# Adaptive-modulation products for the gates and MLP features moved to the vector engine and spread over the attention hooks, with a reordered first-batch input loop and a new PSUM bank order

A Trainium2 kernel in Tile, reviewed for correctness before it was run.

## The reference

~~~python
import numpy as np
import jax
import jax.numpy as jnp
def _softmax(x, axis=-1):
    return jax.nn.softmax(x, axis=axis)
def _gelu(x):
    return jax.nn.gelu(x, approximate=True)
def _silu(x):
    return jax.nn.silu(x)
def _sigmoid(x):
    return jax.nn.sigmoid(x)
def _layernorm(x, axis=-1, eps=1e-05):
    m = jnp.mean(x, axis=axis, keepdims=True)
    v = jnp.var(x, axis=axis, keepdims=True)
    return (x - m) / jnp.sqrt(v + eps)
def _scatter_add(tgt, idx, src, axis=0):
    return tgt.at[idx].add(src)
def _segment_sum(src, seg, n):
    return jax.ops.segment_sum(src, seg, n)
kernel_name = 'mk_cond_seq_d1_seqx_r2_beb6f3'
def setup_inputs(seed: int=0):
    np.random.seed(seed)
    _w = jnp.asarray
    def _rec_inputs():
        import jax
        import jax.numpy as jnp
        _rk = jax.random.key(seed)
        x = 1.648e-05 + 1 * jax.random.normal(jax.random.fold_in(_rk, 1), (2, 2048, 576), jnp.float32)
        _lenS = 2048 - jax.random.randint(jax.random.fold_in(_rk, 7), (2,), 0, max(1, 2048 // 4) + 1, jnp.int32)
        _lenS2 = 2048 - jax.random.randint(jax.random.fold_in(_rk, 8), (2,), 0, max(1, 2048 // 4) + 1, jnp.int32)
        cond_1152 = 0.00914911 + 1.00357 * jax.random.normal(jax.random.fold_in(_rk, 11), (2, 576), jnp.float32)
        return (x, cond_1152)
    x, cond_1152 = _rec_inputs()
    def _L0_cond_setup():
        import jax, jax.numpy as jnp
        import numpy as np
        HID = 576
        HEADS = 16
        HD = HID // HEADS
        MLP = int(HID * 4.0)
        def _ln(x, eps, gamma=None, beta=None):
            mu = jnp.mean(x, axis=-1, keepdims=True)
            var = jnp.mean(jnp.square(x - mu), axis=-1, keepdims=True)
            y = (x - mu) / jnp.sqrt(var + eps)
            if gamma is not None:
                y = y * gamma + beta
            return y
        key = jax.random.key(seed)
        ks = jax.random.split(key, 12)
        B, N, C = (8, 512, HID)
        s = lambda k, *sh: jax.random.normal(k, sh, dtype=jnp.float32) * 0.02
        return {'x': jax.random.normal(ks[0], (B, N, C), dtype=jnp.float32), 'c': jax.random.normal(ks[1], (B, C), dtype=jnp.float32), 'w_qkv': s(ks[2], C, 3 * C), 'b_qkv': jnp.zeros((3 * C,), jnp.float32), 'w_proj': s(ks[3], C, C), 'b_proj': jnp.zeros((C,), jnp.float32), 'qn_g': jnp.ones((HD,), jnp.float32), 'qn_b': jnp.zeros((HD,), jnp.float32), 'kn_g': jnp.ones((HD,), jnp.float32), 'kn_b': jnp.zeros((HD,), jnp.float32), 'w1': s(ks[4], C, MLP), 'b1': jnp.zeros((MLP,), jnp.float32), 'w2': s(ks[5], MLP, C), 'b2': jnp.zeros((C,), jnp.float32), 'w_ada': s(ks[6], C, 6 * C), 'b_ada': jnp.zeros((6 * C,), jnp.float32)}
    _L0_cond_all = _L0_cond_setup()
    _L0_cond_in = {k: v for k, v in _L0_cond_all.items() if k in ('w_qkv', 'b_qkv', 'w_proj', 'b_proj', 'qn_g', 'qn_b', 'kn_g', 'kn_b', 'w1', 'b1', 'w2', 'b2', 'w_ada', 'b_ada')}
    del _L0_cond_all
    return {'x': x, 'cond_1152': cond_1152, 'L0_cond_w_qkv': _L0_cond_in['w_qkv'], 'L0_cond_b_qkv': _L0_cond_in['b_qkv'], 'L0_cond_w_proj': _L0_cond_in['w_proj'], 'L0_cond_b_proj': _L0_cond_in['b_proj'], 'L0_cond_qn_g': _L0_cond_in['qn_g'], 'L0_cond_qn_b': _L0_cond_in['qn_b'], 'L0_cond_kn_g': _L0_cond_in['kn_g'], 'L0_cond_kn_b': _L0_cond_in['kn_b'], 'L0_cond_w1': _L0_cond_in['w1'], 'L0_cond_b1': _L0_cond_in['b1'], 'L0_cond_w2': _L0_cond_in['w2'], 'L0_cond_b2': _L0_cond_in['b2'], 'L0_cond_w_ada': _L0_cond_in['w_ada'], 'L0_cond_b_ada': _L0_cond_in['b_ada']}
def reference(x, cond_1152, L0_cond_w_qkv, L0_cond_b_qkv, L0_cond_w_proj, L0_cond_b_proj, L0_cond_qn_g, L0_cond_qn_b, L0_cond_kn_g, L0_cond_kn_b, L0_cond_w1, L0_cond_b1, L0_cond_w2, L0_cond_b2, L0_cond_w_ada, L0_cond_b_ada):
    import jax
    import jax.numpy as jnp
    def _L0_cond_ref(x, c, w_qkv, b_qkv, w_proj, b_proj, qn_g, qn_b, kn_g, kn_b, w1, b1, w2, b2, w_ada, b_ada):
        import jax, jax.numpy as jnp
        import numpy as np
        HID = 576
        HEADS = 16
        HD = HID // HEADS
        MLP = int(HID * 4.0)
        def _ln(x, eps, gamma=None, beta=None):
            mu = jnp.mean(x, axis=-1, keepdims=True)
            var = jnp.mean(jnp.square(x - mu), axis=-1, keepdims=True)
            y = (x - mu) / jnp.sqrt(var + eps)
            if gamma is not None:
                y = y * gamma + beta
            return y
        B, N, C = x.shape
        H, hd = (HEADS, HD)
        scale = hd ** (-0.5)
        mod = jax.nn.silu(c) @ w_ada + b_ada
        sh_msa, sc_msa, g_msa, sh_mlp, sc_mlp, g_mlp = jnp.split(mod, 6, axis=1)
        xn = _ln(x, 1e-06)
        xn = xn * (1 + sc_msa[:, None, :]) + sh_msa[:, None, :]
        qkv = (xn @ w_qkv + b_qkv).reshape(B, N, 3, H, hd)
        q, k, v = (qkv[:, :, 0], qkv[:, :, 1], qkv[:, :, 2])
        q = _ln(q, 1e-05, qn_g, qn_b)
        k = _ln(k, 1e-05, kn_g, kn_b)
        attn = jnp.einsum('bqhd,bkhd->bhqk', q, k) * scale
        attn = jax.nn.softmax(attn, axis=-1)
        o = jnp.einsum('bhqk,bkhd->bqhd', attn, v).reshape(B, N, C)
        o = o @ w_proj + b_proj
        x = x + g_msa[:, None, :] * o
        xn2 = _ln(x, 1e-06)
        xn2 = xn2 * (1 + sc_mlp[:, None, :]) + sh_mlp[:, None, :]
        h = jax.nn.gelu(xn2 @ w1 + b1, approximate=False)
        m = h @ w2 + b2
        x = x + g_mlp[:, None, :] * m
        return x
    x = _L0_cond_ref(x, cond_1152, L0_cond_w_qkv, L0_cond_b_qkv, L0_cond_w_proj, L0_cond_b_proj, L0_cond_qn_g, L0_cond_qn_b, L0_cond_kn_g, L0_cond_kn_b, L0_cond_w1, L0_cond_b1, L0_cond_w2, L0_cond_b2, L0_cond_w_ada, L0_cond_b_ada)
    return x
~~~

## The kernel before

This version passed the check below.

Parts that the change does not touch are left out, as marked.

~~~python
from contextlib import ExitStack, contextmanager
import concourse.bass as bass
import concourse.tile as tile
from concourse import mybir
from concourse.masks import make_identity
from concourse._compat import with_exitstack
F32 = mybir.dt.float32
F32R = mybir.dt.float32r
I32 = mybir.dt.int32
AF = mybir.ActivationFunctionType
ALU = mybir.AluOpType
AX = mybir.AxisListType
PSUM = bass.MemoryType.PSUM
P = 128
BOUND = 32.0
FULL = 4
NKC = FULL + 1
DIMS = 32
@with_exitstack
def dit_block(
    ctx: ExitStack,
    tc: tile.TileContext,
# ... lines 23 to 40 left out
):
    nc = tc.nc
    B, N, C = x.shape
    MLP = w1.shape[1]
    HD = qn_g.shape[0]
    H = C // HD
    NT = N // P
    NPAIR = H // 2
    HALF = C // 2
    BLK = 512
    NBLK = N // BLK
    TPB = BLK // P
    NF = MLP // P
    HV = HD + 1
    NQK = 2 * C // P
    SCALE = HD**-0.5
    const = ctx.enter_context(tc.tile_pool(name="const", bufs=1))
    dram = ctx.enter_context(tc.tile_pool(name="dram", bufs=1, space=bass.MemoryType.DRAM))
    psum = {}
    @contextmanager
    def psum_pools():
        with (
            tc.tile_pool(name="ps_s", bufs=3, space=PSUM) as psum["s"],
            tc.tile_pool(name="ps_a", bufs=1, space=PSUM) as psum["a"],
# ... lines 65 to 67 left out
    def s_tile():
        if "next" in turns:
            turns["next"] = (turns["next"] - 1) % 4
            return psum["s"].tile([P, 2, 512], F32, tag=f"s{turns['next']}", name="s")
        return psum["s"].tile([P, 2, 512], F32, tag="s", name="s")
    def bank():
        if "ring" in turns:
            turns["ring"] = (turns["ring"] + 1) % 8
            tag = f"b{turns['order'][turns['ring']]}"
            return psum["b"].tile([P, 512], F32, tag=tag, name="b")
        return psum["b"].tile([P, 512], F32, tag="b", name="b") if "b" in psum else s_tile()[:, 0, :]
    def acc_tile():
        return psum["a"].tile([P, 512], F32, tag="acc", name="acc")
    def opened(name, bufs=1, side="left"):
        stack = ExitStack()
        pool = stack.enter_context(tc.tile_pool(name=name, bufs=bufs, side=side, reuse_waits="tile"))
        return pool, stack.close
    def opened_psum(**bufs):
        stack = ExitStack()
        for n, count in bufs.items():
            psum[n] = stack.enter_context(
                tc.tile_pool(name=f"ps_{n}", bufs=count, space=PSUM, reuse_waits="tile")
            )
        def close():
            stack.close()
            for n in bufs:
# ... lines 94 to 101 left out
    ident = const.tile([P, P], F32, name="ident")
    make_identity(nc, ident)
    eps6 = const.tile([P, 1], F32, name="eps6")
    nc.gpsimd.memset(eps6, 1e-6)
    eps5 = const.tile([P, 1], F32, name="eps5")
    nc.gpsimd.memset(eps5, 1e-5)
    small_sb = const.tile([1, 1], I32, name="small_sb")
    vector_in_order = tc.manual_schedule(engines={mybir.EngineType.DVE, mybir.EngineType.PE})
    vector_in_order.__enter__()
    with tc.tile_pool(name="bound", bufs=1, side="right") as bound:
        gb = bound.tile([1, 2, 2, HD], F32, name="gb")
# ... lines 113 to 115 left out
        neg = bound.tile([1, 2, 2, HD], F32, name="neg")
        nc.vector.tensor_scalar_mul(neg, gb, -1.0)
        nc.vector.tensor_tensor(neg, neg, gb, ALU.max)
        most = bound.tile([1, 2, 2], F32, name="most")
        nc.vector.tensor_reduce(most, neg, AX.X, ALU.max)
        length = bound.tile([1, 2], F32, name="length")
        nc.vector.tensor_reduce(length, most, AX.X, ALU.add)
        product = bound.tile([1, 1], F32, name="product")
        nc.vector.tensor_tensor(product, length[:, 0:1], length[:, 1:2], ALU.mult)
        nc.vector.tensor_scalar(small_sb, product, BOUND / (HD * SCALE), None, ALU.is_le)
    mod = const.tile([P, 4, NKC, B], F32, name="mod")
    gate_dram = dram.tile([4, B, C], F32, name="gate_dram")
    sil = const.tile([P, NKC, 32], F32, name="sil")
    PART = 320
    def gate_rows(pool, which, b):
        g = pool.tile([P, C], F32, name=f"gate_{which}_{b}")
        nc.sync.dma_start(out=g, in_=gate_dram[which, b, :].partition_broadcast(P))
        return g
    def ada_weights(pool, pair):
        was = [pool.tile([P, NKC, C], F32, name="wa") for _ in pair]
# ... lines 136 to 144 left out
        return was
    def ada_step(ps, was, k, i, first, last):
        kk = P if k < FULL else 64
        for a in range(2):
# ... lines 149 to 155 left out
            )
    def ada_rows(was):
        ps = bank()[:, :PART]
        for k in range(NKC):
            for i in range(2):
                ada_step(ps, was, k, i, 0, FULL)
        return ps
    def kept_busy(count):
        for _ in range(count):
            nc.tensor.transpose(psum["idle"], ident, ident)
    def ada_rows_as_they_come(was, between):
        ps = bank()[:, :PART]
        for i in range(2):
# ... lines 169 to 175 left out
        return ps
    def row_parts(pair):
        for c in range(4):
            i, a = divmod(c, 2)
            n = 256 if a == 0 else PART
            yield i, slice(32 * c, 32 * c + B), slice(256 * a, 256 * a + n), slice(0, n)
    def feature_biases(pool, pair, queue):
        bb = pool.tile([P, PART], F32, name="fb", bufs=1)
# ... lines 184 to 188 left out
    def feature_rows(pool, was, bb, ps=None):
        nc.vector.tensor_scalar_add(bb[0:64, :], bb[0:64, :], 1.0)
        ps = ps if ps is not None else ada_rows(was)
        rows = pool.tile([P, 384], F32, name="rows", bufs=1)
        nc.vector.tensor_tensor(rows[:, :PART], ps, bb, ALU.add)
        nc.vector.tensor_tensor(rows[:, PART:], ps[:, 256:PART], bb[:, 256:PART], ALU.add)
        return rows
    def features(rows, whichs):
        tp = bank()[:, :384].rearrange("p (s r) -> p s r", s=3)
        for s in range(3):
# ... lines 199 to 204 left out
    def gate_biases(pool, pair, bias_ins):
        bb = pool.tile([P, 384], F32, name="rows", bufs=1)[:, :PART]
        pb = pool.tile([P, PART], F32, name="pb", bufs=1)
        nc.gpsimd.memset(bb, 0.0)
        nc.gpsimd.memset(pb, 0.0)
        for i, r, f, n in row_parts(pair):
            b_j = b_ada[pair[i] * C : (pair[i] + 1) * C]
            nc.sync.dma_start(out=bb[r, n], in_=b_j[f].partition_broadcast(B))
            nc.sync.dma_start(out=pb[r, n], in_=bias_ins[i][f].partition_broadcast(B))
        return bb, pb
    def gates(was, rows, pair, whichs):
        bb, pb = rows
        ps = ada_rows(was)
        nc.vector.tensor_tensor(bb, ps, bb, ALU.add)
        nc.vector.tensor_tensor(pb, bb, pb, ALU.mult)
        for i, r, f, n in row_parts(pair):
            nc.sync.dma_start(out=gate_dram[whichs[i], :, f], in_=bb[r, n])
            nc.sync.dma_start(out=gate_dram[whichs[i] + 1, :, f], in_=pb[r, n])
    GATES = ((2, 5), (0, 2), (b_proj, b2))
    LATER = ((4, 3), (3, 2))
    gb_rows = const.tile([P, 2, 2], F32, name="gb_rows")
    gb_at = const.tile([P, 2, 2, 2], F32, name="gb_at")
    x_first = const.tile([P, C + 64], F32, name="x_first")
    def rows_measured(pool, xt):
        return rows_rooted(pool, rows_taken_in(pool, xt))
    def rows_taken_in(pool, xt):
        st = pool.tile([P, 2, 6], F32, name="st", bufs=2)
        for a in range(2):
            nc.vector.bn_stats(st[:, a, :], xt[:, a * HALF : (a + 1) * HALF])
        mv = pool.tile([P, 2], F32, name="mv", bufs=2)
        nc.vector.bn_aggr(mv, st.rearrange("p a s -> p (a s)"))
        std = pool.tile([P, 1], F32, name="std", bufs=2)
        nc.scalar.activation(std, mv[:, 1:2], AF.Sqrt, bias=eps6)
        return mv, std
    def rows_rooted(pool, measures):
        mv, std = measures
        rstd = pool.tile([P, 1], F32, name="rstd", bufs=2)
        nc.vector.reciprocal(rstd, std)
        return mv[:, 0:1], rstd
    def rows_normed(pool, xt, repeated=True, mv=None):
        mean, rstd = rows_rooted(pool, mv) if mv is not None else rows_measured(pool, xt)
        nc.vector.tensor_scalar(xt[:, :C], xt[:, :C], mean, rstd, ALU.subtract, ALU.mult)
# ... lines 247 to 249 left out
    with psum_pools(), tc.tile_pool(name="ada", bufs=2) as ada:
        raw = ada.tile([P, NKC, B], F32, name="raw")
# ... lines 252 to 281 left out
    def gains_by_partition():
        for n, g_in, b_in in (("k", kn_g, kn_b), ("q", qn_g, qn_b)):
            gt = const.tile([P, 1], F32, name=f"gain_{n}")
            bt = const.tile([P, 1], F32, name=f"bias_{n}")
# ... lines 286 to 291 left out
    b1_sb = const.tile([P, NF], F32, name="b1_sb")
    nc.gpsimd.dma_start(out=b1_sb, in_=b1_t)
    x1_dram = dram.tile([B, N, C], F32, name="x1_dram")
    def row_norm(pool, xt):
        st = pool.tile([P, 2, 6], F32, name="st")
        for a in range(2):
            nc.vector.bn_stats(st[:, a, :], xt[:, a * HALF : (a + 1) * HALF])
        mv = pool.tile([P, 2], F32, name="mv")
        nc.vector.bn_aggr(mv, st.rearrange("p a s -> p (a s)"))
        std = pool.tile([P, 1], F32, name="std")
        nc.scalar.activation(std, mv[:, 1:2], AF.Sqrt, bias=eps6)
        rstd = pool.tile([P, 1], F32, name="rstd")
        nc.vector.reciprocal(rstd, std)
        xn = pool.tile([P, C + 64], F32, name="xn")
        nc.vector.tensor_scalar(xn[:, :C], xt, mv[:, 0:1], rstd, ALU.subtract, ALU.mult)
        nc.vector.tensor_copy(xn[:, C:], xn[:, 512:576])
        return xn[:, :512], xn[:, 512:]
    def transposed(src, tail, apart=False):
        ps = s_tile()
        t4, t1 = ps[:, 0, :], (s_tile() if apart else ps)[:, 1, :]
# ... lines 312 to 314 left out
        return t4, t1
    def modulated(dst, src, which, b, apart=False):
        t4, t1 = transposed(*src, apart)
        for k in range(NKC):
# ... lines 319 to 325 left out
    def part_tiles(pool, cols, **bufs):
        return (
            pool.tile([P, FULL, cols], F32, name="xnt", **bufs),
            pool.tile([P, 2, cols], F32R, name="xnt4", **bufs),
            pool.tile([P, P], F32, name="tail", bufs=2),
# ... lines 331 to 338 left out
    def modulated_parts(dst, cols, t4, t1, which, b):
        for k in range(FULL):
            nc.scalar.activation(dst[0][:, k, cols], t4[:, k * P : (k + 1) * P], AF.Identity, **affine(which, k, b))
        last_modulated(dst, cols, t1, which, b)
    def weight_parts(dst, src, steps=(0, 1)):
        if 0 in steps:
            nc.scalar.copy(dst[0:64], src)
# ... lines 346 to 367 left out
    def attention_inputs(b, qk, vt, vv):
        with tc.tile_pool(name=f"a1_{b}", bufs=1) as a1, tc.tile_pool(name=f"a2_{b}", bufs=3) as a2:
            wq = a1.tile([P, NKC, 3 * C], F32, name="wq")
            bq = a1.tile([P, 3 * C], F32, name="bq")
# ... lines 372 to 376 left out
            def normed(t):
                xt = a2.tile([P, C], F32, name="xt")
                nc.sync.dma_start(out=xt, in_=x[b, t * P : (t + 1) * P, :])
                xnt = a2.tile([P, NKC, P], F32, name="xnt")
# ... lines 381 to 402 left out
            def head_norm(t):
                both = qk[:, :, t, :].rearrange("p w (h d) -> p w h d", d=HD)
                sums = a2.tile([P, 2, H], F32, name="sums")
# ... lines 406 to 410 left out
                sq = a2.tile([P, 2, H, HD], F32, name="sq", bufs=2)
                nc.scalar.activation(sq.rearrange("p w h d -> p w (h d)"), qk[:, :, t, :], AF.Square)
                var = a2.tile([P, 2, H], F32, name="var")
                nc.vector.tensor_reduce(var, sq, AX.X, ALU.add)
                nc.scalar.activation(var, var, AF.Sqrt, bias=eps5, scale=1.0 / HD)
                inv = a2.tile([P, 2, H], F32, name="inv")
# ... lines 417 to 426 left out
    def attention(b, qk, vt):
        with tc.tile_pool(name=f"b1_{b}", bufs=1) as b1p, tc.tile_pool(name=f"b2_{b}", bufs=2) as b2p:
            stage = {}
            for n in ("k", "q", "m"):
                for i in range(2):
                    st = b1p.tile([P, TPB, 2, 64], F32, name=f"stage_{n}{i}")
# ... lines 433 to 435 left out
                    stage[n, i] = st
            def by_feature(n, p, blk, dst, g):
                st = stage[n, blk % 2]
                src = qk[:, 1 if n == "k" else 0, blk * TPB : (blk + 1) * TPB, p * 2 * HD : (p + 1) * 2 * HD]
# ... lines 440 to 449 left out
            def prepare(p, i):
                if i < NBLK:
                    if i == 0:
                        kts[p] = b2p.tile([P, N], F32, name="kt", bufs=3)
                    by_feature("k", p, i, kts[p][:, i * BLK : (i + 1) * BLK], "k")
                else:
                    qt = b2p.tile([P, BLK], F32, name="qt", bufs=5)
                    by_feature("q", p, i - NBLK, qt, "q")
                    qts[p, i - NBLK] = qt
            def largest(p, step):
                t, kq = divmod(step, NBLK)
                blk, i = divmod(t, TPB)
                if i == 0 and kq == 0:
                    maxima[p, blk] = b2p.tile([P, TPB, 2, NBLK], F32, name="mx", bufs=6)
# ... lines 464 to 474 left out
            def shifted_q(p, qb):
# ... lines 476 to 479 left out
                qt = b2p.tile([P, BLK], F32, name="qs")
                by_feature("m", p, qb, qt, "q")
                return qt
            def scores(p, qt, kc):
# ... lines 484 to 489 left out
                pt = b2p.tile([P, 2, BLK], F32, name="pt", bufs=3)
                nc.scalar.activation(pt, ps, AF.Exp, scale=SCALE)
                return pt
            def values(p, acc, pt, kc):
                for h in range(2):
                    v0 = (kc * H + 2 * p + h) * HV
# ... lines 496 to 502 left out
            def finish(p, qb, acc):
                ot = b2p.tile([P, BLK], F32, name="ot")
# ... lines 505 to 509 left out
                inv = b2p.tile([P, TPB, 2], F32, name="inv")
# ... lines 511 to 545 left out
    def projection(b, qk):
        with tc.tile_pool(name=f"c1_{b}", bufs=1) as c1, tc.tile_pool(name=f"c2_{b}", bufs=3) as c2:
            wp = c1.tile([P, NKC, C], F32, name="wp")
            load_rows(wp, w_proj)
            g1, gb1 = gate_rows(c1, 0, b), gate_rows(c1, 1, b)
            def by_feature(t):
                ott = c2.tile([P, NKC, P], F32, name="ott")
                tail = c2.tile([P, 2, 64], F32, name="tail")
# ... lines 554 to 561 left out
            for t in range(NT):
                xt = c2.tile([P, C], F32, name="xt")
# ... lines 564 to 573 left out
                x1 = c2.tile([P, C], F32, name="x1")
# ... lines 575 to 578 left out
    def block_of_any():
        gains_by_partition()
        with tc.tile_pool(name="ada_later", bufs=2) as ada:
# ... lines 582 to 584 left out
        with tc.tile_pool(name="qkv", bufs=1) as qkvp:
            for b in range(B):
                qk = qkvp.tile([P, 2, NT, C], F32, name="qk")
                vt = qkvp.tile([P, NT * H * HV + 64 - HV], F32, name="vt")
# ... lines 589 to 592 left out
        with tc.tile_pool(name="m1", bufs=1) as m1, tc.tile_pool(name="m2", bufs=2) as m2:
            w1_sb = m1.tile([P, NKC, MLP], F32, name="w1_sb")
# ... lines 595 to 597 left out
            w2_sb = m1.tile([P, NF, C], F32, name="w2_sb")
# ... lines 599 to 604 left out
            ht = m1.tile([P, NF, BLK], F32, name="ht")
            g2 = [gate_rows(m1, 2, b) for b in range(B)]
            gb2 = [gate_rows(m1, 3, b) for b in range(B)]
            def block_inputs(n):
                b, blk = divmod(n, NBLK)
                x1 = m2.tile([P, TPB, C], F32, name="x1")
# ... lines 611 to 614 left out
                xnt = m2.tile([P, NKC, BLK], F32, name="xnt")
# ... lines 616 to 621 left out
            for n in range(B * NBLK):
# ... lines 623 to 637 left out
                for i in range(TPB):
# ... lines 639 to 648 left out
                    y = m2.tile([P, C], F32, name="y")
# ... lines 650 to 652 left out
                    nc.gpsimd.dma_start(out=out[b, t0 : t0 + P, :], in_=y)
    def head_rows(first, count=HD):
        at = first
        while at < first + count:
# ... lines 657 to 659 left out
    def block_of_small():
        xs = {}
        def token_tiles(count, width=C, squares=1):
            pool, close = opened("xs", side="right")
            more = [pool.tile([P, width], F32, name=f"xt{i}") for i in range(count - 1)]
# ... lines 665 to 668 left out
        def outs_opened():
            outs, close = opened("outs", side="right")
            held["qo"] = outs.tile([P, NKC, N], F32, name="qo")
            held["spare"] = outs.tile([P, 11, C], F32, name="spare")
# ... lines 673 to 676 left out
        vt = kv.tile([P, NT * H * HV + 64 - HV], F32, name="vt")
        vv = vt[:, 0 : NT * H * HV].rearrange("p (t h e) -> p t h e", t=NT, h=H)
        km = [kv.tile([P, N // 2], F32, name="km0"), None]
        qm = [kv.tile([P, BLK], F32, name="qm0"), None]
        ke = [kv.tile([P, N // 2], F32, name=f"ke{i}") for i in range(2)]
        qe = [kv.tile([P, BLK], F32, name=f"qe{i}") for i in range(2)]
        for t in (*ke, *qe):
            nc.gpsimd.memset(t, 0.0)
        high = kv.tile([P, BLK], F32R, name="high")
        ended = kv.tile([P, BLK], F32, name="ended")
        met = kv.tile([1, 1], F32, name="met")
        def not_sooner(there):
            nc.vector.tensor_copy(met, there[0:1, 0:1])
        low_k, low_q, sign_k, sign_q = (kv.tile([P, 1], F32, name=f"part{i}") for i in range(4))
# ... lines 691 to 697 left out
        den_dram = dram.tile([B, NPAIR, NBLK, 2, BLK], F32, name="den_dram")
        qk_rows = {}
        def rows_taken(queue, main, ends, halves, first, src, dst):
            rest = HD - DIMS
            for c in halves:
# ... lines 703 to 710 left out
        def rows_chosen(work):
            at = {i: work.tile([P, P], F32, name=f"sel{i}") for i in range(2)}
# ... lines 713 to 757 left out
        def take_k_block(t0, t1):
            c, k0 = divmod(t0 * P, N // 2)
            dst, rows = slice(k0, k0 + (t1 - t0) * P), slice(64 * c, 64 * c + 64)
            rows_taken(nc.sync, km[0], ke[0], (c,), C, lambda c: slice(t0 * P, t1 * P), dst)
            def made(by_act=True):
                if not by_act:
                    scaled(km[0][rows, dst], km[0][rows, dst], rows, 1)
# ... lines 765 to 800 left out
        def centred(part, queue=None):
            heads = part.rearrange("p k (h d) -> p k h d", d=HD)
            n = heads.shape[1] * heads.shape[2]
            sums = xs["pool"].tile([P, FULL * H // 2], F32, name="sums", bufs=2)[: part.shape[0], :n]
# ... lines 805 to 813 left out
        def block_sums(wq, sums, w):
            def block(k, a):
                return wq[:, 2 * k : 2 * k + 2, :].rearrange("p k (w a f) -> p k w a f", w=3, a=2)[:, :, :, a, :]
            for i, (one, other) in enumerate((
# ... lines 818 to 823 left out
        def weight_tiles():
            pool, close = opened("wq")
            wq = pool.tile([P, FULL, 3 * C], F32, name="wq")
            wq4 = pool.tile([P, 3 * C], F32R, name="wq4")
            bq = pool.tile([P, 3 * C], F32, name="bq")
            return pool, (wq, wq4, bq), close
        def first_weights(then):
            pool, (wq, wq4, bq), close = weight_tiles()
            raw = pool.tile([64, 3 * C], F32, name="raw_rows")
# ... lines 833 to 848 left out
            def made(w, halves_of=(0, 1)):
                for a in halves_of:
                    centred(wq[:, :, w * C + a * HALF : w * C + (a + 1) * HALF], nc.gpsimd)
            def ends_made(w, steps=(0, 1)):
                part = slice(w * C, (w + 1) * C)
                if w < 2:
                    centred(raw[:, part].unsqueeze(1), nc.vector)
                weight_parts(wq4[:, part], raw[:, part], steps)
            sums = pool.tile([P, 4, 2, 3, HALF], F32, name="weight_sums")
            wq4_less = pool.tile([P, 3, HALF], F32R, name="wq4_less")
# ... lines 859 to 867 left out
            by_head = pool.tile([2 * H, HD], F32, name="by_head")
            nc.gpsimd.dma_start(out=by_head, in_=b_qkv[0 : 2 * C].rearrange("(h d) -> h d", d=HD))
            def bias_made():
                mean = pool.tile([2 * H, 1], F32, name="mean")
# ... lines 872 to 874 left out
                saved["bq"] = dram.tile([2 * C], F32, name="bq_kept")
# ... lines 876 to 880 left out
            saved["wq4"] = dram.tile([6, P, HALF], F32, name="wq4_kept")
# ... lines 882 to 886 left out
            saved["less"] = dram.tile([3, P, HALF], F32, name="less_kept")
# ... lines 888 to 891 left out
        def kept_weights():
# ... lines 893 to 905 left out
            return (wq, wq4, bq), close, None
        def tile_loaded(src, queue):
            xt = xs["tiles"].pop(0)
            xs["tiles"].append(xt)
# ... lines 910 to 913 left out
        SQ = 32
# ... lines 915 to 917 left out
        def row_begun(xt):
            mv, std = rows_taken_in(xs["pool"], xt)
            mean = xs["pool"].tile([P, 1], F32, name="of_row", bufs=4)
# ... lines 921 to 923 left out
        def row_scaled(xt, std):
            rstd = xs["pool"].tile([P, 1], F32, name="of_row", bufs=4)
            nc.vector.reciprocal(rstd, std)
            nc.scalar.activation(xt[:, :C], xt[:, :C], AF.Copy, scale=rstd)
        def squares_turned(xt, queue, squares=None):
            if squares is None:
                squares = xs["pool"].tile([P, C], F32, name="squares", bufs=xs["squares"])
            nc.vector.transpose(squares, xt[:, :C])
            xs["count"] = xs.get("count", 0) + 1
            turned = dram.tile([C, P], F32, name=f"turned{xs['count']}")
# ... lines 934 to 938 left out
            return turned
        def turned_loaded(dst, cols, turned, queue):
            full, parts, _ = dst
            queue.dma_start(out=full[:, :, cols], in_=turned[0:512, :].rearrange("(k p) n -> p k n", p=P))
            for r0 in (0, 64):
                queue.dma_start(out=parts[r0 : r0 + 64, 1, cols].bitcast(F32), in_=turned[512:576, :])
        def turned_modulated(dst, cols, which, b):
# ... lines 946 to 949 left out
            last_modulated(dst, cols, parts[:, 1, cols].bitcast(F32), which, b)
        def input_loaded(turned, queue, pool=None):
            xnt = part_tiles(pool, P, bufs=1) if pool else part_tiles(xs["pool"], P, bufs=3)
            turned_loaded(xnt, slice(0, P), turned, queue)
# ... lines 954 to 966 left out
        def inputs(b, weights, making, work, xnts, turned, loaded):
            wq, wq4, bq = weights
            both, squares, taken = {}, {}, []
            def squared(t, w0=0, w1=2):
                if squares.get("t") != (t, w0):
                    squares.update(t=(t, w0), sq=work.tile([P, 2 * C], F32, name="sq", bufs=1))
                part = slice(w0 * C, w1 * C)
                nc.scalar.activation(squares["sq"][:, part], both[t][:, part], AF.Square)
            def head_scale(t, w0=0, w1=2, meanwhile=()):
                n, part = (w1 - w0) * H, slice(w0 * C, w1 * C)
                var = work.tile([P, 2 * H], F32, name="var", bufs=2)[:, :n]
# ... lines 978 to 983 left out
                inv = work.tile([P, 2 * H], F32, name="inv", bufs=2)[:, :n]
# ... lines 985 to 987 left out
            qk_rows["dram"] = dram.tile([2 * C, N], F32, name=f"qk{b}")
# ... lines 989 to 993 left out
            def turned_tile():
                return work.tile([P, 2 * C], F32, name="turned_qk", bufs=2)
            def by_feature(t):
                turned_qk = turned_tile()
                nc.vector.transpose(turned_qk, both[t])
                for w in range(2):
                    part = turned_qk[:, w * C : (w + 1) * C].rearrange("p (k j) -> p k j", j=SQ)
                    at = slice(t % 2 * SQ, (t % 2 + 1) * SQ)
                    for g in range(P // SQ):
                        dst = by_square[t, g] if w else in_turn[t // 2][g][:, :, at]
                        nc.sync.dma_start(out=dst, in_=part[g * SQ : (g + 1) * SQ])
            def product(w, t, ps=None, steps=(0, 1)):
                ps = ps or s_tile()
                full, parts, _ = xnts[t]
# ... lines 1008 to 1018 left out
            def biased(w, ps, t):
                bias = halves(bq[:, w * C : (w + 1) * C])
                if w < 2:
                    if b == 0 and t not in both:
                        both[t] = work.tile([P, 2, C], F32, name="pair", bufs=3).rearrange("p t f -> p (t f)")
                    rows = both[w, t] if b else both[t][:, w * C : (w + 1) * C]
                    nc.vector.tensor_tensor(halves(rows), ps[:, :, :HALF], bias, ALU.add)
                else:
# ... lines 1027 to 1032 left out
                    )
            def asked(t):
                if t < NT:
                    loaded[t] = tile_loaded(x[b, t * P : (t + 1) * P, :], nc.gpsimd)
# ... lines 1037 to 1039 left out
            def bias_asked():
                rows, first = (work.tile([P, HALF], F32, name="one", bufs=2)[0:12, :] for _ in range(2))
# ... lines 1042 to 1053 left out
                spread = work.tile([P, HALF], F32R, name="bias_spread")
                ones = work.tile([P, 6, P], F32R, name="ones")
# ... lines 1056 to 1071 left out
            def single_tile():
                return work.tile([P, HALF], F32, name="one", bufs=2)
# ... lines 1074 to 1130 left out
            def token_sums(t0):
                a, c = xnts[t0][0], xnts[t0 + 1][0]
                more = work.tile([P, 3, 2, P], F32, name="more", bufs=2)
# ... lines 1134 to 1138 left out
                return more
            def features_begun(t):
                if t < NT and t not in xnts:
                    xnts[t] = input_loaded(turned.pop(t), nc.gpsimd, work if t % 4 == 3 else None)
            def pair_opened(w, t0):
                pairs[w] = work.tile([P, 2, C], F32, name="pair", bufs=4 if b else 3)
                both.update({(w, t0 + t): pairs[w][:, t, :] for t in range(2)})
            def flat(w):
                return pairs[w].rearrange("p t f -> p (t f)")
            def finishing(w, t0):
# ... lines 1149 to 1151 left out
                def squares_made():
                    held_["sq"] = work.tile([P, 2 * C], F32, name="sq", bufs=1)
                    nc.scalar.activation(held_["sq"], pair, AF.Square)
                def summed_up():
                    var = held_["var"] = work.tile([P, n], F32, name="var", bufs=2)
# ... lines 1157 to 1159 left out
                def divided():
                    inv = work.tile([P, n], F32, name="inv", bufs=2)
# ... lines 1162 to 1198 left out
            def second_batch():
                sums = work.tile([P, 4, 2, 3, HALF], F32, name="weight_sums")
                less = work.tile([P, 3, HALF], F32R, name="wq4_less")
# ... lines 1202 to 1230 left out
                return in_pairs(2, [qt], (sums, less, spread, ones), more)
            def in_pairs(begin, rest, fixed, more, beside=lambda t0, place: None, later=()):
                for t0 in range(begin, NT, 2):
                    last = t0 == NT - 2
# ... lines 1235 to 1338 left out
            measured = {}
            def row_measured(t):
                if t < NT:
                    measured[t] = row_begun(loaded[t])
            def row_divided(t):
                if t < NT:
                    row_scaled(loaded[t], measured.pop(t))
            def row_turned(t, queue=nc.sync):
                if t < NT:
                    turned[t] = squares_turned(loaded.pop(t), queue)
# ... lines 1349 to 1381 left out
            biased(1, k, 2)
            by_feature(0)
            row_divided(6)
            head_scale(1)
            features_begun(5)
            input_modulated(b, xnts[4])
            squared(2)
            row_turned(6)
            spread, ones = bias_rows(*bias)
            ends_apart(0, single_tile())
            for t in range(3, first):
                features_begun(t + 3)
                q = product(0, t)
                k = product(1, t)
                if t + 1 < first:
                    row_measured(t + 4)
                biased(0, q, t)
                if t + 1 < first:
                    by_feature(t - 2)
                    row_divided(t + 4)
                else:
                    input_modulated(b, xnts[t + 2])
                    more = token_sums(first)
                head_scale(t - 1, meanwhile=[lambda: biased(1, k, t)])
                if t + 1 < first:
                    ends_apart(t - 2, single_tile())
                    input_modulated(b, xnts[t + 2])
                else:
                    row_measured(t + 4)
                    by_feature(t - 2)
                    row_divided(t + 4)
                squared(t)
                row_turned(t + 4)
                v = product(2, t)
                biased(2, v, t)
                if t + 1 < first:
                    sums_made(2 * (t - 3))
                    ends_less(t - 3)
            by_feature(first - 2)
            return in_pairs(first, [], (sums, less, spread, ones), more, beside, [first + 3])
        NG = NT // 4
        def attend(b, pool, hooks, key_rows):
            def scores(p, qb, g):
                i, j = p % 2, qb % 2
                pts = []
                for k0 in (2 * g * P, (2 * g + 1) * P):
                    keys = slice(k0, k0 + P)
                    banks = [bank() for _ in range(4)]
                    for k, q, first in (
                        (km[i], qm[j], True),
# ... lines 1432 to 1436 left out
                    for c in range(2):
                        pt = pool.tile([P, 2, BLK], F32, name="pt", bufs=5)
# ... lines 1439 to 1455 left out
            def finish(p, qb, ot, den=None):
                if den is None:
                    den = pool.tile([P, BLK], F32, name="den")
# ... lines 1459 to 1476 left out
            for p, qb, g in [*steps, (None, None, None)]:
# ... lines 1478 to 1486 left out
                if behind is not None:
# ... lines 1488 to 1490 left out
                    if bg == 0:
                        last = (bp, bqb) == (NPAIR - 1, NBLK - 1)
                        ot = spare[9][:, :BLK] if last else pool.tile([P, BLK], F32, name="ot", bufs=2)
# ... lines 1494 to 1513 left out
        def output_weights(b):
            pool, close = opened("wp", side="right")
            wp = pool.tile([P, FULL, C], F32, name="wp")
            wp4 = pool.tile([P, 1, HALF], F32, name="wp4")
# ... lines 1518 to 1520 left out
        def paired_weights(b):
            pool, close = opened("wp", side="right")
            wp = pool.tile([P, FULL, C], F32, name="wp")
            wp4 = pool.tile([P, 1, HALF], F32, name="wp4")
            less = pool.tile([64, HALF], F32, name="wp4_less")
            sums = pool.tile([P, 3, 2, HALF], F32, name="wp_sums")
# ... lines 1527 to 1561 left out
        def outputs_in_pairs(b, weights, first_sums, scratch, behind):
# ... lines 1563 to 1582 left out
            def seven(t0, more):
# ... lines 1584 to 1617 left out
                return out
            def summed(t0, pair):
                for t in (t0, t0 + 1):
                    x1 = x1s.pop(t)
# ... lines 1622 to 1646 left out
        def rows_ahead(src, count, places):
            mv = xs["pool"].tile([P, NT, 2], F32, name="mvs", bufs=1)
            rstd = xs["pool"].tile([P, NT], F32, name="rstds", bufs=1)
# ... lines 1650 to 1653 left out
            def measure(t, at=None):
                at = rows(t) if at is None else at
                st = xs["pool"].tile([P, 2, 6], F32, name="st", bufs=2)
# ... lines 1657 to 1678 left out
        def outputs(b, weights, between, scratch, turned_of=lambda t: None):
# ... lines 1680 to 1685 left out
            def evicted(ts):
                for t in ts:
                    product = pool.tile([P, C], F32, name="product", bufs=2)
# ... lines 1689 to 1745 left out
        for b in range(B):
# ... lines 1747 to 1756 left out
            close_work()
            turns.clear()
            close_outs = outs_opened()
            att, close_att = opened("att")
            close_psum()
            close_psum = opened_psum(b=1)
            for i in range(8):
                psum["b"].tile([P, 512], F32, tag=f"b{i}", name="b")
            turns["ring"] = 7
            turns["order"] = ((4, 1, 0, 5, 7, 2, 6, 3), (0, 1, 6, 7, 5, 2, 4, 3))[b]
            km[1] = att.tile([P, N // 2], F32, name="km1")
            qm[1] = att.tile([P, BLK], F32, name="qm1")
            opening = {"making": []}
            def ada_opened():
                opening["ada"], opening["close"] = opened("ada_later", 2, side="right")
                opening["was"] = ada_weights(opening["ada"], GATES[0])
                opening["gates"] = gate_biases(opening["ada"], GATES[0], GATES[2])
            def ada_gates():
                gates(opening["was"], opening["gates"], *GATES[:2])
                opening["was"] = ada_weights(opening["ada"], LATER[0])
                opening["biases"] = feature_biases(opening["ada"], LATER[0], nc.sync)
            def ada_feature_rows():
                opening["rows"] = feature_rows(opening["ada"], opening["was"], opening["biases"])
            def ada_features():
                features(opening["rows"], LATER[1])
                opening["close"]()
            def output_opened():
                if b + 1 < B:
                    *opening["wp"], making = paired_weights(b)
                    opening["making"] += making
                else:
                    opening["wp"] = output_weights(b)
            hooks = {
                (4, 0, 1): output_opened,
            }
# ... lines 1792 to 1799 left out
            def turned_early(t):
                opening["turned"][t] = turn(t)
            def also(block, g, do):
                at = (*divmod(block, NBLK), g)
                before = hooks.get(at)
                hooks[at] = (lambda: (before(), do())[0]) if before else do
            if b + 1 == B:
                for t in range(TPB + 1):
                    also(2 + t, 0, lambda t=t: load(t))
                    also(4 + t, 1, lambda t=t: turned_early(t))
            else:
                hooks |= {
                    (0, 2, 1): ada_opened,
                    (1, 0, 2): ada_gates,
                    (2, 0, 2): ada_feature_rows,
                    (2, 0, 3): ada_features,
                }
                for t in range(NT):
                    also(3 + t // 2, t % 2, lambda t=t: load(t))
                    also(4 + t // 2, 1 + t % 2, lambda t=t: measure(t))
                    also(14 + t, 0, lambda t=t: load(t))
                    also(14 + t, 1, lambda t=t: turned_early(t))
                also(13, 0, root)
                for i in range(7):
                    also(20 + i, 2, lambda i=i: (opening["making"][i](), None)[1])
                first_sums = held["spare"][:, 6:8, :].rearrange("p a f -> p (a f)")[:, 0 : 6 * P]
                first_sums = first_sums.rearrange("p (i k c) -> p i k c", i=3, k=2)
# ... lines 1827 to 1841 left out
            if b + 1 < B:
                for i in range(4):
                    psum["s"].tile([P, 2, 512], F32, tag=f"s{i}", name="s")
# ... lines 1845 to 1864 left out
        HF = NF // 2
        MH = MLP // 2
        PAIR = 2 * P
        NB = B * NBLK
        NPART = BLK // PAIR
        QUARTER = HALF // 2
        WSIZE = 31 * QUARTER
        operands = [dram.tile([7, P, HF, PAIR], F32, name=f"operands{n}") for n in range(NB)]
        mb, close_mb = opened("mb")
        wb = mb.tile([P, HF, 7, 2, P], F32, name="wb")
        mx, close_mx = opened("mx")
        xnts = [
            (
                mx.tile([P, FULL, BLK], F32, name=f"xnt{i}"),
                mx.tile([P, 2, BLK], F32R, name=f"parts{i}"),
                mx.tile([P, P], F32, name=f"tail{i}"),
# ... lines 1881 to 1885 left out
        wr = [mw.tile([P, MH], F32R, name=f"wr{i}") for i in range(3)]
# ... lines 1887 to 1932 left out
        w_first = m2.tile([P, 3, WSIZE], F32, name="w_first")
        operand = [m2.tile([P, HF, PAIR], F32, name="operand0")]
        first_sums = m2.tile([P, 3, FULL, P], F32, name="first_sums")
        close_xs = token_tiles(3)
        m1, close_m1 = opened("m1")
        ss = {m: m1.tile([P, 2, PAIR], F32, name=f"s{m}") for m in (1, 2, 4)}
        css = [m1.tile([P, 7, PAIR], F32, name=f"cs{i}") for i in range(3)]
        stack = ExitStack()
        banks = stack.enter_context(tc.tile_pool(name="ps_m", bufs=1, space=PSUM, reuse_waits="tile"))
        ps_m = [banks.tile([P, 3, 512], F32, name=f"m{i}") for i in range(2)]
        ps_m1 = banks.tile([P, 2, PAIR], F32, name="one")
        def token_sums(n):
# ... lines 1945 to 1949 left out
            nc.vector.tensor_tensor(ss[4], a01, ss[2], ALU.subtract)
        def sums_of(side):
            flat = ps_m[side].rearrange("p b c -> p (b c)")
            return {m: flat[:, i * PAIR : (i + 1) * PAIR] for i, m in enumerate((4, 2, 6, 3, 5, 7))} | {
                1: ps_m1[:, side, :]
            }
        def whole_part(n, f, side):
            a = xnts[n % 2][0]
            t = [slice(0, PAIR), slice(PAIR, BLK)]
# ... lines 1959 to 1968 left out
            for m in (2, 4, 1, 5, 6, 7, 3) if n == f == 0 else (2, 4, 5, 6, 7, 3, 1):
                for k in range(2):
# ... lines 1971 to 1976 left out
                    )
        def last_part(n, f, side):
            a = xnts[n % 2][1]
            out_m = sums_of(side)
            for m, w, t in ((2, 0, 0), (4, 2, 1), (7, 1, 1), (3, 1, 0)):
                for i in range(2):
# ... lines 1983 to 1988 left out
                    )
        def hidden_made(n, f, side):
            cs = css[(n * HF + f) % 3]
            flat = ps_m[side].rearrange("p b c -> p (b c)")
# ... lines 1993 to 2035 left out
        w_kept = dram.tile([7, P, WSIZE], F32, name="w_kept")
        def weights_made(c):
# ... lines 2038 to 2044 left out
            def load():
                for dst, k, n in ((all_[:, 0], 0, 0), (side, 0, 1), (all_[:, 1], 1, 0), (all_[:, 2], 1, 1)):
# ... lines 2047 to 2049 left out
                    )
            def stored(j, count, src):
                j += 7 * c if not tail else 28
                dst = w_kept[:, :, j * QUARTER : (j + count) * QUARTER].rearrange("i p f -> p i f")
# ... lines 2054 to 2096 left out
        OSIZE = HF * PAIR
# ... lines 2098 to 2174 left out
        for m in (4, 3):
            weight_spots[m] = hs.tile([P, WSIZE], F32, name=f"w{m}")
        ws = {m: w_first[:, i, :] for i, m in enumerate((1, 2, 6))} | weight_spots
        sums[0].append(hs.tile([P, FULL, P], F32, name="fourth"))
# ... lines 2179 to 2211 left out
        def combined_blocks(out_m, outs):
            one = hs.tile([P, QUARTER], F32, name="one", bufs=2)
            nc.scalar.copy(one, out_m[1])
            r = hs.tile([P, 2, HALF], F32, name="r", bufs=9)
# ... lines 2216 to 2223 left out
            return r
        def rows_of(n, t, a, tensor):
            b, t0 = divmod(n * BLK, N)
            t0 += t * PAIR
            return tensor[b, t0 : t0 + PAIR, a * HALF : (a + 1) * HALF].rearrange("(t p) f -> p t f", p=P)
        def residual_rows(n, t, a, bias):
            xr = hs.tile([P, 2, HALF], F32, name="xr", bufs=4)
# ... lines 2231 to 2234 left out
            return xr
        def finished(z, n, t, a, xr, gate):
            part = gate[:, a * HALF : (a + 1) * HALF].unsqueeze(1).to_broadcast([P, 2, HALF])
            nc.vector.tensor_tensor(z, z, part, ALU.mult)
            nc.vector.tensor_tensor(z, z, xr, ALU.add)
            nc.gpsimd.dma_start(out=rows_of(n, t, a, out), in_=z)
        def last_finished(z, out_m, outs, n, t, a, xr, gate):
            part = gate[:, a * HALF : (a + 1) * HALF].unsqueeze(1).to_broadcast([P, 2, HALF])
            one = hs.tile([P, QUARTER], F32, name="one", bufs=2)
            nc.scalar.copy(one, out_m[1])
            r = hs.tile([P, 2, HALF], F32, name="r", bufs=9)
# ... lines 2246 to 2261 left out
        def batch_gates(b):
            if b not in gates_of:
                gates_of[b] = [hs.tile([P, C], F32, name=f"gate{j}") for j in range(2)]
# ... lines 2265 to 2272 left out
        for i, (n, m) in enumerate(products):
# ... lines 2274 to 2298 left out
            elif m == 5:
                fifth, z12 = r, hs.tile([P, 2, HALF], F32, name="r", bufs=9)
# ... lines 2301 to 2325 left out
def kernel(**inputs):
# ... lines 2327 to 2343 left out
    for name, a in laid_out.items():
        a = _np.ascontiguousarray(a)
        arrays[f"in_{name}_dram"] = a
        args.append(nc.dram_tensor(f"in_{name}_dram", a.shape, _mybir.dt.from_np(a.dtype), kind="ExternalInput").ap())
    args.append(nc.dram_tensor("out_0_dram", given["x"].shape, _mybir.dt.float32, kind="ExternalOutput").ap())
# ... lines 2349 to 2353 left out
~~~

## The change

During batch 0's attention, the later adaptive rows (two gates, then the MLP scale and shift) are now formed on the vector engine in small steps. Each step multiplies weight rows by the SiLU scalar of their partition; the bias rides along as a 65th row against a 1.0 in `sil`. A 32x32 transpose, a free-axis reduction and tiny matmuls with a folded identity (one for the gates, four for the features) then finish the sum over partitions, so the tensor engine loses only a few instructions to this work. The first-batch input loop issues the value product earlier and regroups its last trip, and the bank ring order is retuned for the new number of `bank()` calls.

~~~diff
--- before.py
+++ after.py
@@ -219,8 +219,73 @@
         nc.vector.tensor_tensor(pb, bb, pb, ALU.mult)
         for i, r, f, n in row_parts(pair):
             nc.sync.dma_start(out=gate_dram[whichs[i], :, f], in_=bb[r, n])
             nc.sync.dma_start(out=gate_dram[whichs[i] + 1, :, f], in_=pb[r, n])
+    def biases_as_rows(was, pair):
+        for wa, j in zip(was, pair):
+            nc.sync.dma_start(out=wa[64:65, FULL, :], in_=b_ada[j * C : (j + 1) * C].unsqueeze(0))
+    def rows_multiplied(pool, was, red):
+        stt = nc.vector.scalar_tensor_tensor
+        steps = []
+        for i, wa in enumerate(was):
+            acc = pool.tile([P, C], F32, name="of_first", bufs=1)
+            dsts = (acc, wa[:, 0, :])
+            for b, dst in enumerate(dsts):
+                steps.append(
+                    lambda wa=wa, dst=dst, b=b: nc.vector.tensor_scalar(
+                        dst, wa[:, 0, :], sil[:, 0, b : b + 1], None, ALU.mult
+                    )
+                )
+                for k in range(1, NKC):
+                    kk = slice(0, P if k < FULL else 65)
+                    steps.append(
+                        lambda wa=wa, dst=dst, kk=kk, k=k, b=b: stt(
+                            dst[kk], wa[kk, k, :], sil[kk, k, b : b + 1], dst[kk], ALU.mult, ALU.add
+                        )
+                    )
+            for b, dst in enumerate(dsts):
+                turned = wa[:, 1 + b, :]
+                steps.append(lambda dst=dst, turned=turned: nc.vector.transpose(turned, dst))
+                steps.append(
+                    lambda i=i, b=b, turned=turned: nc.vector.tensor_reduce(
+                        red[:, i, b, 0:18], turned.rearrange("p (j r) -> p j r", r=32), AX.X, ALU.add
+                    )
+                )
+        return steps
+    def gate_products(pool, pair, bias_ins):
+        pb = pool.tile([80, 32], F32, name="pb", bufs=1)
+        nc.gpsimd.memset(pb, 0.0)
+        for i in range(2):
+            for b in range(B):
+                r = slice(40 * i + 20 * b, 40 * i + 20 * b + 18)
+                nc.sync.dma_start(out=pb[r, :], in_=bias_ins[i].rearrange("(j c) -> j c", c=32))
+        return pb
+    def gates_summed(pool, red, of_column, pb, whichs):
+        gate = pool.tile([80, 32], F32, name="gate_parts", bufs=1)
+        ps = bank()[0:80, 0:32]
+        nc.tensor.matmul(ps, red.rearrange("p i b j -> p (i b j)"), of_column, start=True, stop=True)
+        nc.vector.tensor_copy(gate, ps)
+        nc.vector.tensor_tensor(pb, gate, pb, ALU.mult)
+        for i in range(2):
+            for b in range(B):
+                r = slice(40 * i + 20 * b, 40 * i + 20 * b + 18)
+                for e, src in enumerate((gate, pb)):
+                    nc.sync.dma_start(
+                        out=gate_dram[whichs[i] + e, b, :].rearrange("(j c) -> j c", c=32), in_=src[r, :]
+                    )
+    def features_summed(red, of_column, whichs):
+        ps = bank()[:, : 4 * NKC].rearrange("p (i b k) -> p i b k", i=2, b=B)
+        nc.vector.tensor_copy(red[:, :, :, 18:20], red[:, :, :, 16:18])
+        by_place = red.rearrange("p i b (k q) -> p q (i b k)", q=4)
+        flat = ps.rearrange("p i b k -> p (i b k)")
+        for q in range(4):
+            nc.tensor.matmul(flat[32 * q : 32 * q + 32, :], of_column, by_place[:, q, :], start=True, stop=True)
+        for i in range(2):
+            dst, src = mod[:, whichs[i], :, :], ps[:, i].rearrange("p b k -> p k b")
+            if i == 0:
+                nc.vector.tensor_scalar_add(dst, src, 1.0)
+            else:
+                nc.vector.tensor_copy(dst, src)
     GATES = ((2, 5), (0, 2), (b_proj, b2))
     LATER = ((4, 3), (3, 2))
     gb_rows = const.tile([P, 2, 2], F32, name="gb_rows")
     gb_at = const.tile([P, 2, 2, 2], F32, name="gb_at")
@@ -1389,9 +1454,10 @@
             row_turned(6)
             spread, ones = bias_rows(*bias)
             ends_apart(0, single_tile())
             for t in range(3, first):
-                features_begun(t + 3)
+                if t + 1 < first:
+                    features_begun(t + 3)
                 q = product(0, t)
                 k = product(1, t)
                 if t + 1 < first:
                     row_measured(t + 4)
@@ -1402,22 +1468,25 @@
                 else:
                     input_modulated(b, xnts[t + 2])
                     more = token_sums(first)
                 head_scale(t - 1, meanwhile=[lambda: biased(1, k, t)])
+                v = product(2, t)
                 if t + 1 < first:
                     ends_apart(t - 2, single_tile())
                     input_modulated(b, xnts[t + 2])
-                else:
-                    row_measured(t + 4)
-                    by_feature(t - 2)
-                    row_divided(t + 4)
-                squared(t)
-                row_turned(t + 4)
-                v = product(2, t)
-                biased(2, v, t)
-                if t + 1 < first:
+                    squared(t)
+                    row_turned(t + 4)
+                    biased(2, v, t)
                     sums_made(2 * (t - 3))
                     ends_less(t - 3)
+                else:
+                    features_begun(t + 3)
+                    row_measured(t + 4)
+                    squared(t)
+                    biased(2, v, t)
+                    row_divided(t + 4)
+                    by_feature(t - 2)
+                    row_turned(t + 4)
             by_feature(first - 2)
             return in_pairs(first, [], (sums, less, spread, ones), more, beside, [first + 3])
         NG = NT // 4
         def attend(b, pool, hooks, key_rows):
@@ -1762,25 +1831,41 @@
             close_psum = opened_psum(b=1)
             for i in range(8):
                 psum["b"].tile([P, 512], F32, tag=f"b{i}", name="b")
             turns["ring"] = 7
-            turns["order"] = ((4, 1, 0, 5, 7, 2, 6, 3), (0, 1, 6, 7, 5, 2, 4, 3))[b]
+            turns["order"] = ((6, 7, 4, 5, 1, 2, 0, 3), (0, 1, 6, 7, 5, 2, 4, 3))[b]
             km[1] = att.tile([P, N // 2], F32, name="km1")
             qm[1] = att.tile([P, BLK], F32, name="qm1")
             opening = {"making": []}
             def ada_opened():
-                opening["ada"], opening["close"] = opened("ada_later", 2, side="right")
-                opening["was"] = ada_weights(opening["ada"], GATES[0])
-                opening["gates"] = gate_biases(opening["ada"], GATES[0], GATES[2])
-            def ada_gates():
-                gates(opening["was"], opening["gates"], *GATES[:2])
-                opening["was"] = ada_weights(opening["ada"], LATER[0])
-                opening["biases"] = feature_biases(opening["ada"], LATER[0], nc.sync)
-            def ada_feature_rows():
-                opening["rows"] = feature_rows(opening["ada"], opening["was"], opening["biases"])
-            def ada_features():
-                features(opening["rows"], LATER[1])
-                opening["close"]()
+                pool, opening["close"] = opened("ada_later", 2, side="right")
+                nc.gpsimd.memset(sil[64:65, FULL, 0:B], 1.0)
+                of_column = pool.tile([P, 32], F32, name="of_column", bufs=1)
+                steps = [
+                    lambda: nc.vector.tensor_reduce(
+                        of_column, ident.rearrange("p (g c) -> p c g", c=32), AX.X, ALU.add
+                    )
+                ]
+                def asked(pair):
+                    was = ada_weights(pool, pair)
+                    biases_as_rows(was, pair)
+                    return was
+                def summed_over(was):
+                    red = pool.tile([P, 2, B, 20], F32, name="red", bufs=2)
+                    nc.gpsimd.memset(red, 0.0)
+                    return red, rows_multiplied(pool, was, red)
+                red, first_steps = summed_over(asked(GATES[0]))
+                pb = gate_products(pool, GATES[0], GATES[2])
+                steps += first_steps
+                def second():
+                    gates_summed(pool, red, of_column, pb, GATES[1])
+                    later, second_steps = summed_over(asked(LATER[0]))
+                    opening["steps"] += [*[lambda: None] * 14, *second_steps, *[lambda: None] * 4]
+                    opening["steps"].append(lambda: (features_summed(later, of_column, LATER[1]), opening["close"]())[0])
+                opening["steps"] = [*steps, *[lambda: None] * 4, second]
+            def ada_steps(count):
+                for step in [opening["steps"].pop(0) for _ in range(min(count, len(opening["steps"])))]:
+                    step()
             def output_opened():
                 if b + 1 < B:
                     *opening["wp"], making = paired_weights(b)
                     opening["making"] += making
@@ -1807,14 +1892,12 @@
                 for t in range(TPB + 1):
                     also(2 + t, 0, lambda t=t: load(t))
                     also(4 + t, 1, lambda t=t: turned_early(t))
             else:
-                hooks |= {
-                    (0, 2, 1): ada_opened,
-                    (1, 0, 2): ada_gates,
-                    (2, 0, 2): ada_feature_rows,
-                    (2, 0, 3): ada_features,
-                }
+                also(2, 1, ada_opened)
+                for block in range(4, 16):
+                    for g, count in enumerate((2, 3, 2)):
+                        also(block, g, lambda count=count: ada_steps(count))
                 for t in range(NT):
                     also(3 + t // 2, t % 2, lambda t=t: load(t))
                     also(4 + t // 2, 1 + t % 2, lambda t=t: measure(t))
                     also(14 + t, 0, lambda t=t: load(t))
~~~

## The check

The check is the build for the chip, then a run in the instruction-level simulator with its race detector on. The run must end, and the outputs must be finite and agree with the reference within bounds. The ways it can end:

A. it passes
B. a data race: two accesses to the same memory (SBUF, PSUM or DRAM) that nothing orders, a PSUM bank conflict among them
C. a semaphore race: a wait that different increments can meet, or an increment or clear that is not ordered with a wait and can change what the wait sees
D. deadlock or hang: instructions wait on each other for ever, whether the build finds the cycle, the simulator stops, or the run times out
E. NaN or inf turns up in an output or on the way
F. wrong values: finite, but they differ from the reference by more than the check allows
G. a read of memory that was never written or still holds another tile's data, or an access out of bounds
H. the build refuses the kernel: no space, an operand or instruction that the hardware rules do not allow, or a check of the builder such as low-precision accumulation
I. the chip stops the program with an error

## The review, before the run

**Step count against hook slots.** `ada_opened` runs at block 2, g=1.
- Each weight tile gives 2×(1+4) products plus 2×2 transpose and reduce steps, which is 14, so 28 per pair.
- The first list is 1+28+4+1 = 34 steps. Hooks pop 2, 3, 2 per block from block 4, so 33 are gone after block 8, g=1. `second` then runs alone at block 8, g=2, because `min(count, len(...))` stops at one.
- It appends 14+28+4+1 = 47 steps. Blocks 9 to 15 offer 49, so the last step, with `opening["close"]()`, falls at block 15, g=1.
- `output_opened` opens "wp" on the same right side at block 16, g=1. Last-in-first-out order holds, with one block to spare.

**SBUF space.** The pool holds `wa` 2×11520, `of_first` 2304, `red` 2×320 and three 128-byte tiles, about 26.4 KB. Before it held about 27.1 KB. It stays open longer, but no visible code opens another right-side pool before block 16.

**Slots.** `of_first` has `bufs=1` and both of its tiles are created before any step runs. A slot is given at first write. All accesses to the first tile come earlier in the forced DVE order than the second's first write, so there is no cycle. The second pair of `wa` tiles is requested after every step on the first pair has been emitted.

**In-place reuse of `wa`.** For b=1 the accumulator is `wa[:, 0, :]`, written only after b=0 has read it. `wa[:, 1 + b, :]` becomes the transpose target only after all products of both batches. The lambdas bind `wa`, `dst`, `kk`, `k`, `b`, `i` and `turned` by default argument.

**Layout.** After the block transpose and reduction, `red[32g+r, i, b, j]` is the group-g sum of column 32j+r. `of_column[p, c]` is 1 where p mod 32 = c.
- Gates: `ps[40i+20b+j, c]` is column 32j+c. This matches the `r` slices and the `(j c) -> j c` DRAM view, and 18×32 = 576.
- Features: j = 4k+q puts column 128k+32q+c at partition 32q+c. Copying 16:18 into 18:20 repeats the last 64 features on partitions 64 to 127, as the old `rows` tile did.
- The group `(i b k)` has strides 40, 20, 4 with counts 2, 2, 5, so it merges into one step of 4.
- `LATER[1]` adds 1 only to the scale (i=0), as before.

**Uninitialised reads.** Products with k=FULL read rows 0:65. Row 64 is written by `biases_as_rows` in `wa` and by the memset in `sil`. `red` and `pb` are zeroed whole before partial writes. The matmul fills all 80×32 of `gate`'s source, and four matmuls cover all 128 partitions of the feature bank.

**PSUM.** The four `start=True` matmuls go to four different quadrants. The Trainium skill's PSUM page says clearing is per bank and quadrant, so they do not disturb each other. `(6, 7, 4, 5, 1, 2, 0, 3)` is a permutation of 0 to 7. The two extra `bank()` calls fall at g=2 and g=1; the old ones were at g=2 and g=3, each taking one bank.

**Operand rules.** All SBUF inputs of each `scalar_tensor_tensor` start at partition 0. The output starts 0, 32, 64, 96 with 32 columns are legal by the skill's TensorE page. `row_parts` implies the old ada matmuls used the same four starts.

**Input loop.** The s_tile order q, k, v is unchanged, assuming the hidden helpers take no such tile. `biased(1, k, t)` is emitted before `product(2, t)`. The product is already used both before and after `ends_apart` of the same weights, so the swap is neutral. In the last trip `features_begun(t + 3)` pops `turned[8]`, made by `row_turned` one trip earlier, and its slot comes from tile 4, already consumed. `row_measured(9)`, `row_divided(9)`, `row_turned(9)` keep their order. `both[3]` is still normalised before `by_feature(3)`.

**DRAM.** `gate_dram` is written at block 8, and `gate_rows` reads it later, at block 16; the DRAM tile tracks this.

**Least trust.** The four feature matmuls into `flat[32 * q : 32 * q + 32, :]` deserve the least trust, since the builder must infer the array tile at partition 96. Next is the helpers of the input loop that are not shown.

Chances: A 84%, B 1%, C 1%, D 4%, E 1%, F 3%, G 2%, H 4%, I 0%.

Forecast: A

## The result

The version passed the check. It also gave the right result on a Trainium2 chip.

## Which parts matter

Each of these was run through the same check:

- the change without its part at lines 1393 to 1393 (from `features_begun(t + 3)`) of the kernel before: passed the check
- the change without its part at lines 1771 to 1816 (from `opening["ada"], opening["close"] = opened("ada_later", 2, side="right"`) of the kernel before: passed the check

## Why

The version passed, and it also gave the right result on the chip. Five places carried the risk.

**Weights overwritten in place.** `dsts = (acc, wa[:, 0, :])` makes the weight chunk itself the accumulator of batch 1, and `turned = wa[:, 1 + b, :]` reuses two more chunks.
- For each weight tile the step list emits all products of batch 0, then all of batch 1, then the transposes and reductions.
- All 14 steps of a tile run on the vector engine, and Tile makes conflicting accesses to a tile wait in the order in which the code emits them, so each chunk is read before it is overwritten.
- Transposing batch 0 straight after its own products would have replaced `wa[:, 1, :]` before batch 1 read it, giving finite wrong values (not run).
- The default arguments of the lambdas matter as well. A late-bound `dst` or `k` would have run every step that uses it with the loop's last value (not run).

**Steps against hooks.** The first list holds 1 + 28 + 4 + 1 = 34 steps. Blocks 4 to 7 take 28, block 8 takes 2 and 3, and its third hook takes `second` alone.
- `second` appends 14 + 28 + 4 + 1 = 47 steps. Blocks 9 to 14 take 42, and block 15 takes the last five by g=1.
- That last step writes `mod` and calls `opening["close"]()`. `output_opened` sits at `(4, 0, 1)`, which is block 16.
- With `range(4, 15)` five steps would have stayed in the list, so `features_summed` and the close would never have run (not run).

**The sum over partitions.** The block transpose and the reduction leave `red[32g+r, i, b, j]` as the sum of group g for column 32j+r. `of_column` is 1 where p mod 32 equals c, so the matmul adds the four groups.
- For the gates, row 40i+20b+j matches the `r` slices, and 18 × 32 = 576 columns fill the `(j c) -> j c` view.
- For the features, j = 4k+q lands on partition 32q+c, and copying 16:18 into 18:20 repeats the last 64 features in the upper half.
- Without that copy the upper half of the last chunk would come from the zeros of the memset (not run).
- The bias needs both `wa[64:65, FULL, :]` and the 1.0 in `sil[64:65, FULL, 0:B]`, because the last product reads rows 0 to 64.

**PSUM.** The four feature matmuls each use `start=True` in one bank. As the review says, the clearing is limited to the bank and the quadrants written, and each matmul writes its own quadrant.

The old hooks called `bank()` three times (gates, feature rows, features); the new ones call it twice. Leaving out the part at lines 1771 to 1816 kept the new loop and the new `turns["order"]` and still passed. The new order therefore passed the check with either number of calls, and it is a permutation of 0 to 7.

**Input loop.** Leaving out the part at line 1393 also passed. With the unguarded call back at the top of the trip, the later `features_begun(t + 3)` does nothing, because it tests `t not in xnts`. Both places for that call passed the check. In the last trip, t = `first` − 1, the call needs `turned[first + 2]`, which `row_turned(t + 4)` of the trip before has made if there was one.

The evidence does not settle how `ends_apart`, `input_modulated` and the other left-out helpers tolerate the earlier `product(2, t)`, beyond the fact that the whole passed. It also gives no timing.

## On a chip

The version was also run on a Trainium2 chip and was right, so correctness is not left open for those inputs. The Trainium skill's VectorE page names a hang for vector instructions whose two SBUF inputs start in different quadrants; by the code, the inputs of each new `scalar_tensor_tensor` start at partition 0. No timing from simulator or chip is shown, so any gain in speed is open.

## The review in hindsight

The forecast was right. The step that decided it was counting 34 and 47 steps against hooks of 2, 3 and 2, which put the close at block 15 and the next right-side pool at block 16. The element-by-element trace of `red`, `of_column` and the two output layouts closed the case of wrong values in the new adaptive rows.

One real flaw is that the input-loop paragraph speaks of `turned[8]`, tile 4, `row_measured(9)` and `both[3]`. These numbers hold only if `first` is 6, and no printed line sets it. The argument should have been made with `first`: the call needs `turned[first + 2]`, made one trip earlier by `row_turned(t + 4)`.

The bank paragraph names the hooks of the old `bank()` calls but does not count them. There were three, against two now, so the ring's phase changes for the later calls of batch 0's attention; `turns["ring"] = 7` resets it for batch 1.

The place named as least trusted, the matmul output at partition 96, turned out to be accepted.

## What to carry to other kernels

When work is cut into a list of closures that hooks pop, count the steps against the hook slots, including a step that appends more, and check that the closing step falls before the next pool on the same side opens. When an input tile is reused as accumulator or scratch, check that the emitted order finishes every read of a chunk before its first overwrite, and that each closure binds its loop variables. When several `start=True` matmuls share one PSUM bank, check which 32-partition quadrants each writes, since on trn2 the clearing is per bank and quadrant.
